# A change to a kernel

A Trainium2 kernel in raw Bass. Each change is traced through the code before it is run; then its result is given, and at the end why.

## The inputs

From the reference program:

~~~python
kernel_name = 'mk_gnn_preln_d1_gnn_r8_00ccca'
_drawn_inputs = setup_inputs
def setup_inputs(seed: int=0):
    np.random.seed(seed)
    _w = jnp.asarray
    def _rec_inputs():
        import jax
        import jax.numpy as jnp
        _gk = jax.random.key(seed)
        x = -0.0003713 + 1 * jax.random.normal(jax.random.fold_in(_gk, 1), (6250, 256), jnp.float32)
        _s = jax.random.randint(jax.random.fold_in(_gk, 2), (50000,), 0, 6250, jnp.int32)
        _d = jax.random.randint(jax.random.fold_in(_gk, 3), (50000,), 0, 6250, jnp.int32)
        _loop = jnp.arange(6250, dtype=jnp.int32)
        src = jnp.concatenate([_s, _d, _loop])
        dst = jnp.concatenate([_d, _s, _loop])
        _o = jnp.argsort(dst, stable=True)
        src = src[_o]
        dst = dst[_o]
        edge_attr_64 = -9.77346e-05 + 0.999888 * jax.random.normal(jax.random.fold_in(_gk, 12), (106250, 64), jnp.float32)
        return (x, src, dst, edge_attr_64)
    x, src, dst, edge_attr_64 = _rec_inputs()
    def _L0_gnn_setup():
        import jax, jax.numpy as jnp
        import numpy as np
        ALPHA = 0.2
        key = jax.random.key(seed)
        ks = jax.random.split(key, 6)
        N, E, F_IN, F_OUT, E_DIM = (6250, 100000, 256, 256, 64)
        h = jax.random.normal(ks[0], (N, F_IN), dtype=jnp.float32)
        e_feat = jax.random.normal(ks[1], (E, E_DIM), dtype=jnp.float32)
        W = jax.random.normal(ks[2], (F_OUT, F_IN), dtype=jnp.float32) * (1.0 / np.sqrt(F_IN))
        A = jax.random.normal(ks[3], (1, 2 * F_OUT + E_DIM), dtype=jnp.float32) * 0.05
        src = jax.random.randint(ks[4], (E,), 0, N, dtype=jnp.int32)
        dst = jax.random.randint(ks[5], (E,), 0, N, dtype=jnp.int32)
        return {'h': h, 'e_feat': e_feat, 'W': W, 'A': A, 'src': src, 'dst': dst}
    _L0_gnn_all = _L0_gnn_setup()
    _L0_gnn_in = {k: v for k, v in _L0_gnn_all.items() if k in ('W', 'A')}
    del _L0_gnn_all
    return {'x': x, 'src': src, 'dst': dst, 'edge_attr_64': edge_attr_64, 'L0_gnn_W': _L0_gnn_in['W'], 'L0_gnn_A': _L0_gnn_in['A']}
def setup_inputs(seed=0):
    import zlib
    import numpy as np
    out = dict(_drawn_inputs(seed))
    spreads = {}
    factors = {}
    for name, (base, spread) in spreads.items():
        noise = np.random.default_rng([zlib.crc32(name.encode()), seed]).standard_normal(out[name].shape)
        drawn = base * np.exp(spread * noise) if base else spread * noise
        out[name] = jnp.asarray(drawn.astype(out[name].dtype))
    for name, factor in factors.items():
        out[name] = (out[name] * factor).astype(out[name].dtype)
    return out
~~~

## The kernel

This version passes the check below. Parts that the changes do not touch are left out, as marked.

~~~python
from contextlib import ExitStack
import concourse.bass as bass
from concourse import mybir
from concourse.alu_op_type import AluOpType as ALU
ACT = mybir.ActivationFunctionType
F32 = mybir.dt.float32
BF16 = mybir.dt.bfloat16
I32 = mybir.dt.int32
I16 = mybir.dt.int16
AX = mybir.AxisListType
SLOPE = 0.2
EPS = 1e-5
BIG = 2.0 ** 100
TINY = 1e-30
UNROLL = 4
HALO = 64
SHARED = 6
PAD_NODE = 10 ** 6
def on_row(table, index_column):
    return dict(in_=table, in_offset=bass.IndirectOffsetOnAxis(ap=index_column, axis=0), out_offset=None)
# ... lines 21 to 23 left out
    def times(self, m, add=0):
        rest = m * self.c + add
        if self.i is None:
            return rest
        assert rest >= 0, "a wait's value stays above zero"
        return UNROLL * m * self.i + rest
    def turns(self, n, d=0):
        rest = (self.c + d) // n
        return rest if self.i is None else UNROLL // n * self.i + rest
    def plus(self, d):
        return Step(self.c + d, self.i)
def wait(engine, semaphore, value):
    if not isinstance(value, int) or value > 0:
        engine.wait_ge(semaphore, value)
def gnn_kernel(nc, x, src, dst, edge_attr, W, A, out):
    N, F = x.shape
    E, FE = edge_attr.shape
    PN = 125
    TN, EP = N // PN, E // PN
    WN = CH = 128
    NW, NC = -(-N // WN), -(-E // CH)
    LAST_N, LAST_E = N - WN * (NW - 1), E - CH * (NC - 1)
    assert N == TN * PN and E == EP * PN and F == 256
    KF = F // 128
# ... lines 48 to 54 stand in the diff
    assert ON_PE == 2 * NP
    ST = F + 3
# ... lines 57 to 73 stand in the diff
    d_line = nc.dram_tensor("d_line", (N,), F32).ap()
    with ExitStack() as top:
        def sb(name, shape, dt, where=top):
            return where.enter_context(nc.sbuf_tensor(name, shape, dt))
        def ps(name, shape, where=top):
            return where.enter_context(nc.psum_tensor(name, shape, F32))
        def sem(name, where=top):
            return where.enter_context(nc.semaphore(name))
# ... lines 82 to 85 left out
        src_all = sb("src_all", [CH, NB * G], I32)
        rel_all = sb("rel_all", [CH, NB * G], F32)
        flag = sb("flag", [1, 1], I32)
        ae_bc = sb("ae_bc", [CH, FE], F32)
# ... lines 90 to 98 stand in the diff
            hT = sb("hT", [128, NP, 2, KF, PN], F32, ctx)
            w_sb = sb("w_sb", [128, KF, F], F32, ctx)
            a_col = sb("a_col", [128, 2 * KF], F32, ctx)
            a_rep = sb("a_rep", [128, 2 * KF, PN], F32, ctx)
# ... lines 103 to 112 stand in the diff
            rows_f = sb("rows_f", [RB, 2, 10, CH], F32, ctx)
# ... lines 114 to 120 stand in the diff
            line = sb("line", [PN, EP + HALO], I32, ctx)
            line_f = sb("line_f", [PN, EP + HALO], F32, ctx)
            line16 = sb("line16", [PN, EP], I16, ctx)
            rise = sb("rise", [PN, 2, EP], F32, ctx)
            low = sb("low", [CH, 6], F32, ctx)
# ... lines 126 to 138 stand in the diff
            ident_made = sem("ident_made", ctx)
            uv_summed = sem("uv_summed", ctx)
            uv_kept = sem("uv_kept", ctx)
# ... lines 142 to 151 stand in the diff
            h_made = sem("h_made", ctx)
# ... lines 153 to 157 left out
            uv_bc_kept = sem("uv_bc_kept", ctx)
            dots_done = sem("dots_done", ctx)
            dots_made = sem("dots_made", ctx)
            s_kept = sem("s_kept", ctx)
            dots_free = sem("dots_free", ctx)
            table_out = sem("table_out", ctx)
            rows_in = [sem(f"rows_in{s}", ctx) for s in range(2)]
            rows_cast = [sem(f"rows_cast{s}", ctx) for s in range(2)]
            last_in = sem("last_in", ctx)
# ... lines 167 to 173 stand in the diff
            pads_out = sem("pads_out", ctx)
# ... lines 175 to 185 left out
            def steps(engine, one):
                for k in range(NS):
                    one(Step(k))
            with nc.Block() as block:
                @block.sync
                def _(sp):
                    def load(k):
                        for j in range(2):
                            t = NT * k + GRP * j
                            done = x_in[k][j]
                            for p, n in ((0, FRONT_P), (FRONT_P, PN - FRONT_P)):
                                sp.dma_start(x_all[p:p + n, t:t + GRP, :], x_tiles[p:p + n, t:t + GRP, :]).then_inc(done, 16)
                    def store(k):
                        sp.wait_ge(s_kept, k + 1)
                        sp.wait_ge(dots_made, ON_DVE * (k + 1))
                        sp.wait_ge(pool_dots, k + 1)
                        for p, n in ((0, FRONT_P), (FRONT_P, PN - FRONT_P)):
# ... lines 203 to 235 stand in the diff
                @block.gpsimd
                def _(pool):
                    nc.gpsimd.memset(ident[:], 0.0).then_inc(ident_made, 1)
# ... lines 239 to 257 stand in the diff
                        pool.wait_ge(h_made, NT * k + ON_PE + ON_POOL)
                        if k:
                            pool.wait_ge(pool_dots, k)
                        t = NT * k + ON_PE
                        nc.gpsimd.tensor_tensor(products[:], hs[:, t:t + ON_POOL, 0:F],
                                                uv_bc[:, 0:1, :].broadcast_to([PN, ON_POOL, F]), ALU.mult).then_inc(pool_product, 1)
                        for n, half in enumerate((128, 64, 32, 16, 8, 4, 2, 1)):
                            pool.wait_ge(pool_product, 8 * k + n + 1)
                            done, into = (pool_dots, hs[:, t:t + ON_POOL, S:S + 1]) if half == 1 else (
# ... lines 267 to 275 stand in the diff
                    pool.wait_ge(line16_made, 2)
# ... lines 277 to 284 stand in the diff
                    pe.wait_ge(weights_in, 48)
                    for f in range(KF):
                        for c in range(KF):
                            mm = nc.tensor.matmul(uv_ps[:, 2 * f:2 * f + 2], w_sb[:, c, 128 * f:128 * f + 128],
# ... lines 289 to 310 left out
                    def dots(k, q):
                        wait(pe, hT_kept, k.times(NP, q + 1))
                        if q == 0:
                            wait(pe, dots_free, k.times(1, 1))
                        for t in range(2):
                            for f in range(KF):
                                mm = nc.tensor.matmul(dots_ps[:, 2 * q + t, :], hT[:, q, t, f, :], uv_col[:, f, :],
                                                      start=(f == 0), stop=(f == KF - 1))
# ... lines 319 to 333 stand in the diff
                        dots(k, 0)
# ... lines 335 to 341 stand in the diff
                @block.scalar
                def _(act):
                    act.dma_start(w_sb[:], W.rearrange("(c p) i -> p c i", p=128)).then_inc(weights_in, 16)
                    act.dma_start(a_col[:], A[0, 0:2 * F].rearrange("(c p) -> p c", p=128), allow_slow_non_contiguous=True).then_inc(weights_in, 16)
                    act.dma_start(ae_bc[:], A[0, 2 * F:2 * F + FE].partition_broadcast(CH)).then_inc(weights_in, 16)
                    for s, ends in ((0, src_rows), (1, dst_rows)):
                        for p, n in ((0, RB_P), (RB_P, RB - RB_P)):
                            act.dma_start(listed[p:p + n, s], ends[p:p + n]).then_inc(rows_in[s], 16)
                    act.wait_ge(src_set, 1)
                    for given, into in ((src, src_all[0:LAST_E, NC - 1:NC]), (dst, last_i[:])):
# ... lines 352 to 358 stand in the diff
                            wait(act, shift_made, k.times(1, 1))
                        nc.scalar.activation(hs[:, NT * k.c + j, 0:F], x_all[:, bass.ds(k.times(NT, j), 1), :]
                                             .rearrange("p a f -> p (a f)"), ACT.Relu,
                                             bias=shift[:, h, j:j + 1], scale=rstd[:, h, j:j + 1]).then_inc(h_made, 1)
                    def move(k, q):
                        wait(act, h_turned, k.times(NP, q + 1))
                        nc.scalar.copy(hT[:, q].rearrange("p t f n -> p (t f n)"),
                                       turn_ps[:, q, 0:2 * KF * PN]).then_inc(hT_kept, 1)
                    def one(k):
                        for j in range(2, 8):
# ... lines 369 to 375 stand in the diff
                        if k.c + 1 < NS:
                            relu(k.plus(1), 0)
                            relu(k.plus(1), 1)
                        wait(act, dots_done, k.times(1, 1))
# ... lines 380 to 385 stand in the diff
                    root(Step(0))
                    act.wait_ge(hs_set, 1)
                    relu(Step(0), 0)
                    relu(Step(0), 1)
# ... lines 390 to 419 stand in the diff
                        dve.wait_ge(last_made, 1)
                        nc.vector.tensor_scalar(rel_all[0:LAST_E, NC:NC + 1], last_f[:], float(-WN * (NC // G)), None,
                                                ALU.add).then_inc(rows_kept, 1)
# ... lines 423 to 433 left out
                        for n, (m, a) in enumerate(((-1, -WN), (-1, 0), (1, 1 - WN), (1, 1 - 2 * WN), (-1, 0), (-1, 1))):
                            nc.vector.tensor_scalar(bad[:, n:n + 1], low[:, n:n + 1], float(m), float(a), ALU.mult,
# ... lines 436 to 514 stand in the diff
                    nc.vector.tensor_reduce(bad_row[:, 0:1], bad_ps, AX.X, ALU.max).then_inc(bads, 1)
# ... lines 516 to 520 left out
def sorted_path(nc, g):
    d_all, d3, node_id, iota, ae_bc, WT, ident, uv_bc, rows, hs, late_d = (g[k] for k in (
# ... lines 523 to 537 stand in the diff
    PER_WINDOW = len(chunk_list)
# ... lines 539 to 546 left out
    with ExitStack() as ctx:
        def sb(name, shape, dt):
            return ctx.enter_context(nc.sbuf_tensor(name, shape, dt))
        def ps(name, shape):
            return ctx.enter_context(nc.psum_tensor(name, shape, F32))
# ... lines 552 to 558 stand in the diff
# ... lines 559 to 567 left out
# ... lines 568 to 574 stand in the diff
        bwd = sb("bwd", [G, WIDE], F32)
# ... lines 576 to 600 left out
# ... lines 601 to 609 stand in the diff
# ... lines 610 to 642 left out
        def steps(engine, one):
            turns = (NW - 2) // UNROLL - 1
            for c in range(UNROLL):
                one(Step(c))
            with engine.Fori(0, turns) as i:
                for c in range(UNROLL):
                    one(Step(UNROLL + c, i))
            for c in range(UNROLL + UNROLL * turns, NW + 2):
                one(Step(c))
        def has(k, d, n):
            return k.i is not None or 0 <= k.c + d < n
        def window_rows(w):
# ... lines 655 to 664 stand in the diff
# ... lines 665 to 667 left out
        with nc.Block() as block:
            @block.sync
            def _(sp):
                def load(k):
# ... lines 672 to 677 left out
                    else:
                        sp.dma_start(ef[:, h, 0:FULL_CHUNKS], edge_attr[edges:edges + CH * FULL_CHUNKS, :].rearrange(
                            "(g p) c -> p g c", p=CH)).then_inc(loaded[h], 16)
# ... lines 681 to 690 stand in the diff
                        load(k.plus(2))
# ... lines 692 to 715 left out
            def _(pool):
                def one(k):
                    s = k.c % UNROLL
# ... lines 719 to 727 stand in the diff
# ... lines 728 to 817 left out
# ... lines 818 to 824 stand in the diff
                def one_hots(k):
                    h = k.c % 2
                    act.wait_ge(loaded[h], loads_to(k))
# ... lines 828 to 837 left out
                def one(k):
# ... lines 839 to 852 left out
# ... lines 853 to 860 stand in the diff
                    steps(act, one)
                if_sorted(act, body)
            @block.vector
            def _(dve):
# ... lines 865 to 900 left out
                def one(k):
# ... lines 902 to 951 left out
                    if has(k, -2, NW):
                        wait(dve, x_now_in[h], 16 * k.turns(2) + (0 if has(k, -1, NW) else 16))
                        dve.wait_ge(z_made, k.times(1, -1))
                        wait(dve, stored[h], 16 * k.turns(2, -2))
# ... lines 956 to 961 stand in the diff
# ... lines 962 to 991 left out
                    steps(dve, one)
# ... lines 993 to 999 stand in the diff
    with ExitStack() as ctx:
        def sb(name, shape, dt):
            return ctx.enter_context(nc.sbuf_tensor(name, shape, dt))
        def ps(name, shape):
            return ctx.enter_context(nc.psum_tensor(name, shape, F32))
        def sem(name):
            return ctx.enter_context(nc.semaphore(name))
        first = sb("first", [WN, 10, ST], F32)
        later = sb("later", [CH, CH], F32)
        ones = sb("g_ones", [CH, CH], F32)
# ... lines 1010 to 1020 left out
        row = sb("row", [CH, 2, CH], F32)
# ... lines 1022 to 1041 left out
        loaded = sem("g_loaded")
        gathered = sem("g_gathered")
        rows_turned = sem("g_rows_turned")
# ... lines 1045 to 1069 left out
        with nc.Block() as block:
            @block.sync
            def _(sp):
                def body():
# ... lines 1074 to 1079 left out
                    def load(c):
                        sp.dma_start(si[:], src[bass.ds(CH * c, CH)].rearrange("(p a) -> p a", a=1)).then_inc(loaded, 16)
                        sp.dma_start(di[:], dst[bass.ds(CH * c, CH)].rearrange("(p a) -> p a", a=1)).then_inc(loaded, 16)
                        sp.dma_start(ef[:], edge_attr[bass.ds(CH * c, CH), :]).then_inc(loaded, 16)
# ... lines 1084 to 1090 left out
                    with sp.Fori(0, NW) as w:
# ... lines 1092 to 1095 left out
                        sp.dma_start(out[bass.ds(WN * w, WN), :], ob[:]).then_inc(stored, 16)
                    sp.wait_ge(stored, 16 * NW + 16)
                if_unsorted(sp, body)
# ... lines 1099 to 1104 stand in the diff
                                            pattern=[[1, CH]], channel_multiplier=-1).then_inc(made, 1)
# ... lines 1106 to 1231 left out
~~~

## The check

Each version is built for the chip and then run in the instruction-level simulator with its race detector on. The run must end, and the outputs must be finite and agree with the reference within bounds. A version can fail by a data race, a semaphore race, a deadlock, NaN or inf, wrong values, a read of memory that it has not written, or a refusal by the build. The simulator fills memory that was never written with NaN and refuses most reads of bytes that still belong to an earlier tile. The race detector takes semaphore waits and drains, with what follows from them, as order. Queue order serves between TensorE's matmuls and transposes, except in the row-tile case below; on another engine it does not order a compute instruction's write after an earlier compute instruction's read, whatever the distance. It also counts as data races, when nothing orders them, two engines on one PSUM bank and 32-partition quadrant, reads included; two matmuls from different row tiles of one tiling mode into one bank and quadrant; and two Pool instructions in which different Q7 cores both read or both write the same 16 partitions, the cores being counted from each operand's start partition. A wait on an engine's compute instruction covers its earlier compute instructions. Most reads of SBUF or PSUM bytes last written under another tensor's name are refused, padding included.

## Change 1, to the kernel above

~~~diff
--- before.py
+++ after.py
@@ -48,7 +48,7 @@
     ONE, S, ROW = F, F + 1, F + 2
     NT, GRP = 10, 5
     NS = TN // NT
-    NP, ON_PE, ON_POOL = 2, 4, 2
+    NP, ON_PE, ON_POOL = 2, 4, 3
     ON_DVE = NT - ON_PE - ON_POOL
     FULL = 128
     FRONT_P = 112
@@ -57,17 +57,13 @@
     G = -(-NC // NW)
     NB = NW
     assert G * (NW - 1) < NC - 1 and NC <= G * NB - 1
-    FRONT = 192
-    PADDED = FRONT + CH * (NB * G - 2) + CH + HALO
-    BACK = PADDED - FRONT - E
-    BACK_ROWS = next(r for r in (16, 15, 14, 13, 12, 11, 10, 9, 8) if BACK % r == 0 and BACK // r + FRONT // 16 <= 256)
-    assert FRONT >= CH + HALO
+    WIDE = CH + 2 * HALO
+    FIRST = 5
     RB = (NC - 1) // 10
     assert NC == 10 * RB + 1
     src_rows = src[0:E - LAST_E].rearrange("(b c p) -> c b p", b=10, p=CH)
     dst_rows = dst[0:E - LAST_E].rearrange("(b c p) -> c b p", b=10, p=CH)
     RB_P = RB // 16 * 16
-    dst_pad = nc.dram_tensor("dst_pad", (PADDED,), I32).ap()
     dst16_pad = nc.dram_tensor("dst16_pad", (NB * G * CH,), I16).ap()
     table = nc.dram_tensor("node_table", (N, ROW), F32).ap()
     state = nc.dram_tensor("node_state", (N, ST), F32).ap()
@@ -90,9 +86,13 @@
         WT = sb("WT", [128, KF, F], F32)
         ident = sb("ident", [128, 128], F32)
         uv_bc = sb("uv_bc", [PN, 2, F], F32)
+        index = sb("index", [FULL, UNROLL, G], I32)
+        dst_wide = sb("dst_wide", [G, 2, WIDE], I32)
+        gathered = [sem(f"gathered{s}") for s in range(UNROLL)]
         rows = sb("gathered_rows", [FULL, UNROLL, G, ROW], F32)
         hs = rows[0:PN, 1:UNROLL].rearrange("p s g f -> p (s g) f")
         assert (UNROLL - 1) * G >= TN
+        wide_set = sem("wide_set")
         late_d = [NT * k + j for k in range(NS) for j in range(ON_PE, NT)]
         with ExitStack() as ctx:
             x_all = sb("x_all", [PN, TN, F], F32, ctx)
@@ -103,10 +103,12 @@
             ones = sb("ones", [128, PN], F32, ctx)
             uv_col = sb("uv_col", [128, KF, 2], F32, ctx)
             junk = sb("junk", [PN, 2, F], F32, ctx)
+            warm = sb("warm", [128, 1], F32, ctx)
             products = sb("products", [PN, ON_POOL, F], F32, ctx)
             stats = sb("stats", [PN, NT, 6], F32, ctx)
-            nt = {k: sb(f"nt_{k}", [PN, NT], F32, ctx) for k in (
-                "sum", "gap", "sq", "gap2", "sq_all", "var", "std", "inv", "ratio", "step")}
+            nt = {k: sb(f"nt_{k}", [PN, NT], F32, ctx)[:] for k in ("gap", "gap2", "sq_all", "ratio", "step")}
+            var = sb("var", [PN, 2, NT], F32, ctx)
+            std = sb("std", [PN, 2, NT], F32, ctx)
             rstd = sb("rstd", [PN, 2, NT], F32, ctx)
             shift = sb("shift", [PN, 2, NT], F32, ctx)
             listed = sb("listed", [RB, 2, 10, CH], I32, ctx)
@@ -114,7 +116,6 @@
             first_node = sb("first_node", [CH, NB, G], I32, ctx)
             node_i = sb("node_i", [WN, NW + 3], I32, ctx)
             iota_i = sb("iota_i", [CH, 3 * WN], I32, ctx)
-            pad_i = sb("pad_i", [16, 256], I32, ctx)
             pad_16 = sb("pad_16", [G, CH], I16, ctx)
             last_i = sb("last_i", [LAST_E, 1], I32, ctx)
             last_f = sb("last_f", [LAST_E, 1], F32, ctx)
@@ -126,13 +127,17 @@
             bad = sb("bad", [CH, 8], F32, ctx)
             bad_row = sb("bad_row", [1, 2], F32, ctx)
             turn_ps = ps("turn_ps", [128, NP + 1, 512], ctx)
+            norm_ps = ps("norm_ps", [PN, 512], ctx)
+            odd = norm_ps[:, 0:2 * NT].rearrange("p (t m) -> p t m", m=2)
+            nt.update({name: norm_ps[:, 2 * NT + NT * n:3 * NT + NT * n] for n, name in enumerate((
+                "sum0", "sum1", "sq", "inv"))})
             dots_ps = ps("dots_ps", [PN, ON_PE, 2], ctx)
             wt_ps = ps("wt_ps", [128, KF * F], ctx)
             uv_bc_ps = ps("uv_bc_ps", [128, 2, F], ctx)
             small_ps = ps("small_ps", [128, 512], ctx)
             uv_ps = small_ps[:, 0:2 * KF]
             bad_ps = small_ps[0:1, 128:128 + CH]
-            turned_rows = [turn_ps[:, NP, :], uv_bc_ps[:].rearrange("p s f -> p (s f)"), wt_ps[:], small_ps[:]]
+            turned_rows = [turn_ps[:, NP, :], wt_ps[:], small_ps[:]]
             weights_in = sem("weights_in", ctx)
             x_in = [[sem(f"x_in{k}{j}", ctx) for j in range(2)] for k in range(NS)]
             hs_set = sem("hs_set", ctx)
@@ -142,10 +147,13 @@
             wt_turned = sem("wt_turned", ctx)
             wt_kept = sem("wt_kept", ctx)
             src_kept = sem("src_kept", ctx)
-            chain = sem("chain", ctx)
+            sums_linked = sem("sums_linked", ctx)
+            roots_linked = sem("roots_linked", ctx)
+            index_made = sem("index_made", ctx)
             pool_product = sem("pool_product", ctx)
             pool_dots = sem("pool_dots", ctx)
             stat_done = sem("stat_done", ctx)
+            warmed = sem("warmed", ctx)
             var_made = sem("var_made", ctx)
             std_made = sem("std_made", ctx)
             shift_made = sem("shift_made", ctx)
@@ -167,7 +175,8 @@
             src_set = sem("src_set", ctx)
             last_made = sem("last_made", ctx)
             low_set = sem("low_set", ctx)
-            rows_turned = sem("rows_turned", ctx)
+            src_turned = sem("src_turned", ctx)
+            dst_turned = sem("dst_turned", ctx)
             rows_kept = sem("rows_kept", ctx)
             iotas = sem("iotas", ctx)
             pads_made = sem("pads_made", ctx)
@@ -203,33 +212,24 @@
                             sp.dma_start(table_tiles[p:p + n, NT * k:NT * k + NT, :],
                                          hs[p:p + n, NT * k:NT * k + NT, :]).then_inc(table_out, 16)
                     load(0)
-                    load(1)
-                    sp.wait_ge(weights_in, 48)
-                    for k in range(2, NS):
-                        load(k)
                     sp.wait_ge(line_set, 1)
                     for p, n in ((0, FRONT_P), (FRONT_P, PN - 1 - FRONT_P)):
                         sp.dma_start(line[p:p + n, :], bass.AP(tensor=dst.tensor, offset=dst.offset + EP * p,
                                                                ap=[[EP, n], [1, EP + HALO]])).then_inc(line_in, 16)
                     sp.dma_start(line[PN - 1:PN, 0:EP], dst[E - EP:E].rearrange("(p k) -> p k", p=1)).then_inc(line_in, 16)
+                    load(1)
+                    sp.wait_ge(weights_in, 48)
+                    for k in range(2, NS):
+                        load(k)
                     line_of = lambda a: a.rearrange("(p k) -> p k", p=PN)
-                    back = lambda a: a[FRONT + E:PADDED].rearrange("(p k) -> p k", p=BACK_ROWS)
-                    front = lambda a: a[0:FRONT].rearrange("(p k) -> p k", p=16)
-                    tenth = lambda a: a.rearrange("(p k) -> p k", p=10)
-                    sp.dma_start(tenth(dst_pad[FRONT:FRONT + E]), tenth(dst)).then_inc(pads_out, 16)
-                    sp.wait_ge(pads_made, 3)
-                    fc, bc = FRONT // 16, BACK // BACK_ROWS
-                    sp.dma_start(front(dst_pad), pad_i[:, 0:fc]).then_inc(pads_out, 16)
-                    sp.dma_start(back(dst_pad), pad_i[0:BACK_ROWS, fc:fc + bc]).then_inc(pads_out, 16)
+                    sp.wait_ge(pads_made, 1)
                     sp.dma_start(dst16_pad[0:CH].rearrange("(p k) -> p k", p=1), pad_16[0:1, :]).then_inc(pads_out, 16)
                     ends = NB * G * CH - CH - E
                     sp.dma_start(dst16_pad[CH + E:].rearrange("(p k) -> p k", p=2), pad_16[1:3, 0:ends // 2]).then_inc(pads_out, 16)
-                    store(0)
-                    store(1)
-                    sp.wait_ge(pads_out, 16 * 5)
+                    sp.wait_ge(pads_out, 32)
                     sp.wait_ge(line16_made, 1)
                     sp.dma_start(line_of(dst16_pad[CH:CH + E]), line16[:]).then_inc(line16_out, 16)
-                    for k in range(2, NS):
+                    for k in range(NS):
                         store(k)
                     sp.wait_ge(line16_out, 16)
                     sp.wait_ge(table_out, 32 * NS)
@@ -239,19 +239,16 @@
                     pool.wait_ge(ident_made, 1)
                     nc.gpsimd.affine_select(out=ident[:], in_=ident[:], compare_op=ALU.not_equal, fill=1.0, base=0,
                                             pattern=[[-1, 128]], channel_multiplier=1).then_inc(ident_made, 1)
-                    nc.gpsimd.memset(pad_i[:], PAD_NODE).then_inc(iotas, 1)
                     nc.gpsimd.memset(pad_16[:], -1).then_inc(pads_made, 1)
                     nc.gpsimd.memset(src_all[:, NC - 1:], 0).then_inc(src_set, 1)
-                    pool.wait_ge(iotas, 1)
-                    nc.gpsimd.memset(pad_i[:, 0:FRONT // 16], -PAD_NODE).then_inc(pads_made, 2)
                     nc.gpsimd.iota(first_node[:], pattern=[[WN, NB], [0, G]], base=0,
                                    channel_multiplier=0).then_inc(iotas, 1)
                     nc.gpsimd.iota(node_i[:], pattern=[[WN, NW + 3]], base=-WN, channel_multiplier=1).then_inc(iotas, 1)
                     nc.gpsimd.iota(iota_i[:], pattern=[[1, 3 * WN]], base=-WN, channel_multiplier=0).then_inc(iotas, 1)
-                    pool.wait_ge(iotas, 4)
+                    pool.wait_ge(iotas, 3)
                     nc.gpsimd.tensor_copy(node_id[:], node_i[:]).then_inc(iotas, 1)
                     nc.gpsimd.tensor_copy(iota[:], iota_i[:]).then_inc(iotas, 1)
-                    for s in range(2):
+                    def cast(s):
                         pool.wait_ge(rows_in[s], 32)
                         nc.gpsimd.tensor_copy(rows_f[:, s], listed[:, s]).then_inc(rows_cast[s], 1)
                     def dots(k):
@@ -267,9 +264,6 @@
                                 pool_product, products[:, :, 0:half])
                             nc.gpsimd.tensor_tensor(into, products[:, :, 0:half], products[:, :, half:2 * half],
                                                     ALU.add).then_inc(done, 1)
-                    pool.wait_ge(uv_bc_kept, 1)
-                    dots(0)
-                    dots(1)
                     pool.wait_ge(line_in, 48)
                     nc.gpsimd.tensor_copy(line16[:], line[:, 0:EP]).then_inc(line16_made, 1)
                     nc.gpsimd.tensor_copy(line_f[:], line[:]).then_inc(line16_made, 1)
@@ -277,8 +271,17 @@
                     nc.gpsimd.tensor_tensor(rise[:, 0], line_f[:, 1:EP + 1], line_f[:, 0:EP], ALU.subtract).then_inc(rises, 1)
                     nc.gpsimd.tensor_tensor(rise[:, 1], line_f[:, HALO:EP + HALO], line_f[:, 0:EP],
                                             ALU.subtract).then_inc(rises, 1)
+                    cast(0)
+                    pool.wait_ge(uv_bc_kept, 1)
+                    dots(0)
+                    dots(1)
+                    cast(1)
                     for k in range(2, NS):
                         dots(k)
+                    pool.wait_ge(table_out, 32 * NS)
+                    pool.wait_ge(index_made, 1)
+                    for j in range(FIRST):
+                        pool.indirect_dma_start(out=rows[:, 0, j, :], **on_row(table, index[:, 0, j:j + 1])).then_inc(gathered[0], 16)
                 @block.tensor
                 def _(pe):
                     pe.wait_ge(ident_made, 2)
@@ -319,15 +322,12 @@
                         if q == NP - 1:
                             mm.then_inc(dots_done, 1)
                     pe.wait_ge(uv_kept, 1)
-                    def turn_rows():
-                        pe.wait_ge(wt_kept, 1)
-                        pe.wait_ge(uv_bc_kept, 1)
-                        for q in range(4):
-                            pe.wait_ge(rows_cast[q // 2], 1)
-                            for b in range(5):
-                                mm = nc.tensor.transpose(turned_rows[q][0:CH, RB * b:RB * b + RB],
-                                                         rows_f[:, q // 2, 5 * (q % 2) + b, :], ident[0:RB, 0:RB])
-                            mm.then_inc(rows_turned, 1)
+                    def turn_rows(s, q, into):
+                        pe.wait_ge(rows_cast[s], 1)
+                        for b in range(5):
+                            mm = nc.tensor.transpose(into[0:CH, RB * b:RB * b + RB],
+                                                     rows_f[:, s, 5 * q + b, :], ident[0:RB, 0:RB])
+                        mm.then_inc(src_turned if s == 0 else dst_turned, 1)
                     def one(k):
                         turn(k, 0)
                         turn(k, 1)
@@ -335,7 +335,14 @@
                         dots(k, 1)
                     for k in range(NS):
                         if k == 2:
-                            turn_rows()
+                            turn_rows(0, 0, turned_rows[0])
+                        if k == 3:
+                            pe.wait_ge(wt_kept, 1)
+                            turn_rows(1, 0, turned_rows[1])
+                            turn_rows(1, 1, turned_rows[2])
+                        if k == 4:
+                            pe.wait_ge(src_kept, 1)
+                            turn_rows(0, 1, turned_rows[0])
                         one(Step(k))
                     pe.wait_ge(bads, 3)
                     nc.tensor.transpose(bad_ps, bad[:, 6:7], ident[0:CH, 0:CH]).then_inc(bad_turned, 1)
@@ -352,7 +359,7 @@
                         act.dma_start(into, given[E - LAST_E:E].rearrange("(p a) -> p a", a=1)).then_inc(last_in, 16)
                     def root(k):
                         wait(act, var_made, k.times(1, 1))
-                        nc.scalar.activation(nt["std"][:], nt["var"][:], ACT.Sqrt).then_inc(std_made, 1)
+                        nc.scalar.activation(std[:, k.c % 2], var[:, k.c % 2], ACT.Sqrt).then_inc(std_made, 1)
                     def relu(k, j):
                         h = k.c % 2
                         if j == 0:
@@ -369,7 +376,7 @@
                             relu(k, j)
                             if j in (3, 5):
                                 move(k, (j - 3) // 2)
-                            if j == 7 and k.c + 1 < NS:
+                            if j == (7 if k.c else 3) and k.c + 1 < NS:
                                 root(k.plus(1))
                         relu(k, 8)
                         relu(k, 9)
@@ -380,6 +387,7 @@
                         nc.scalar.copy(hs[:, NT * k.c:NT * k.c + ON_PE, S], dots_ps[:, :, 0]).then_inc(s_kept, 1)
                         nc.scalar.copy(d_all[:, bass.ds(k.times(NT), ON_PE)], dots_ps[:, :, 1]).then_inc(dots_free, 1)
                     act.wait_ge(ones_made, 1)
+                    nc.scalar.activation(warm[:], ones[:, 0:1], ACT.Sqrt).then_inc(warmed, 1)
                     act.wait_ge(weights_in, 48)
                     for c in range(2 * KF):
                         nc.scalar.mul(a_rep[:, c, :], ones[:], a_col[:, c:c + 1]).then_inc(a_rep_made, 1)
@@ -390,30 +398,36 @@
                     act.wait_ge(wt_turned, 1)
                     nc.scalar.copy(WT[:].rearrange("p a f -> p (a f)"), wt_ps[:]).then_inc(wt_kept, 1)
                     act.sem_inc(dots_free, 1)
-                    steps(act, one)
-                    for q in range(2):
-                        act.wait_ge(rows_turned, q + 1)
+                    def keep_src(q):
+                        act.wait_ge(src_turned, q + 1)
                         nc.scalar.copy(src_all[:, 5 * RB * q:5 * RB * (q + 1)],
-                                       turned_rows[q][0:CH, 0:5 * RB]).then_inc(src_kept, 1)
+                                       turned_rows[0][0:CH, 0:5 * RB]).then_inc(src_kept, 1)
+                    for k in range(NS):
+                        if k == 3:
+                            keep_src(0)
+                            act.wait_ge(src_kept, 1)
+                            for n in range(2):
+                                nc.scalar.copy(index[:, n, :], src_all[:, G * n:G * n + G]).then_inc(index_made, 1)
+                        one(Step(k))
+                    keep_src(1)
                 @block.vector
                 def _(dve):
-                    links = 9
                     def dot(k, j):
                         first = ON_PE + ON_POOL
                         wait(dve, h_made, k.times(NT, first + j + 1))
                         if ON_DVE * k.c + j >= 2:
                             wait(dve, dots_made, k.times(ON_DVE, j - 1))
                         t = NT * k.c + first + j
-                        nc.vector.tensor_tensor_reduce(junk[:, j % 2, :], hs[:, t, 0:F], uv_bc[:, 0, :],
+                        nc.vector.tensor_tensor_reduce(junk[:, (ON_DVE * k.c + j) % 2, :], hs[:, t, 0:F], uv_bc_ps[0:PN, 0, :],
                                                        1.0, 0.0, ALU.mult, ALU.add, hs[:, t, S:S + 1]).then_inc(dots_made, 1)
                     def edges():
                         dve.wait_ge(rows_kept, 1)
-                        dve.wait_ge(iotas, 2)
+                        dve.wait_ge(iotas, 1)
                         base = first_node[:].rearrange("p k g -> p (k g)")
                         for q in range(2):
-                            dve.wait_ge(rows_turned, 3 + q)
+                            dve.wait_ge(dst_turned, q + 1)
                             cols = slice(1 + 5 * RB * q, 1 + 5 * RB * (q + 1))
-                            nc.vector.tensor_tensor(rel_all[:, cols], turned_rows[2 + q][0:CH, 0:5 * RB], base[:, cols],
+                            nc.vector.tensor_tensor(rel_all[:, cols], turned_rows[1 + q][0:CH, 0:5 * RB], base[:, cols],
                                                     ALU.subtract).then_inc(rows_kept, 1)
                         dve.wait_ge(last_in, 32)
                         nc.vector.tensor_copy(last_f[:], last_i[:]).then_inc(last_made, 1)
@@ -436,79 +450,67 @@
                                                     ALU.add).then_inc(lows, 1)
                         dve.wait_ge(lows, 12)
                         nc.vector.tensor_reduce(bad[:, 6:7], bad[:, 0:6], AX.X, ALU.max).then_inc(bads, 3)
-                    def normal(k, dots_of=None):
-                        def between(n):
-                            if dots_of is not None and n < ON_DVE:
-                                dot(dots_of, n)
+                    def spread(k):
                         h = k.c % 2
+                        total = nt[f"sum{h}"]
                         for j in range(NT):
                             if j % GRP == 0:
                                 wait(dve, x_in[k.c][j // GRP], 32)
                             nc.vector.bn_stats(stats[:, j, :], x_all[:, bass.ds(k.times(NT, j), 1), :]
                                                .rearrange("p a f -> p (a f)")).then_inc(stat_done, 1)
                         wait(dve, stat_done, k.times(NT, NT))
-                        n = [0]
-                        def link(ins):
-                            ins().then_inc(chain, 1)
-                            n[0] += 1
-                            return n[0]
-                        def reads(link_number):
-                            wait(dve, chain, k.times(links, link_number))
-                        mean_e, sq_e, mean_o, sq_o = (stats[:, :, m] for m in (1, 2, 4, 5))
-                        gap = link(lambda: nc.vector.tensor_tensor(nt["gap"][:], mean_e, mean_o, ALU.subtract))
-                        link(lambda: nc.vector.tensor_tensor(nt["sum"][:], mean_e, mean_o, ALU.add))
-                        sq = link(lambda: nc.vector.tensor_tensor(nt["sq"][:], sq_e, sq_o, ALU.add))
-                        reads(gap)
-                        gap2 = link(lambda: nc.vector.tensor_tensor(nt["gap2"][:], nt["gap"][:], nt["gap"][:], ALU.mult))
-                        reads(gap2)
-                        sq_all = link(lambda: nc.vector.scalar_tensor_tensor(
-                            out=nt["sq_all"][:], in0=nt["gap2"][:], scalar=F / 4, in1=nt["sq"][:], op0=ALU.mult, op1=ALU.add))
-                        reads(sq_all)
-                        nc.vector.tensor_scalar(nt["var"][:], nt["sq_all"][:], 1.0 / F, EPS, ALU.mult,
-                                                ALU.add).then_inc(var_made, 1)
-                        between(0)
-                        between(1)
+                        nc.vector.tensor_copy(odd, stats[:, :, 4:6]).then_inc(sums_linked, 1)
+                        wait(dve, sums_linked, k.times(6, 1))
+                        mean_e, sq_e = (stats[:, :, m] for m in (1, 2))
+                        mean_o, sq_o = (odd[:, :, m] for m in range(2))
+                        nc.vector.tensor_tensor(nt["gap"], mean_e, mean_o, ALU.subtract).then_inc(sums_linked, 1)
+                        nc.vector.tensor_tensor(total, mean_e, mean_o, ALU.add).then_inc(sums_linked, 1)
+                        nc.vector.tensor_tensor(nt["sq"], sq_e, sq_o, ALU.add).then_inc(sums_linked, 1)
+                        wait(dve, sums_linked, k.times(6, 2))
+                        nc.vector.tensor_tensor(nt["gap2"], nt["gap"], nt["gap"], ALU.mult).then_inc(sums_linked, 1)
+                        wait(dve, sums_linked, k.times(6, 5))
+                        nc.vector.scalar_tensor_tensor(out=nt["sq_all"], in0=nt["gap2"], scalar=F / 4, in1=nt["sq"],
+                                                       op0=ALU.mult, op1=ALU.add).then_inc(sums_linked, 1)
+                        wait(dve, sums_linked, k.times(6, 6))
+                        nc.vector.tensor_scalar(var[:, h], nt["sq_all"], 1.0 / F, EPS, ALU.mult, ALU.add).then_inc(var_made, 1)
+                    def roots(k):
+                        h = k.c % 2
                         wait(dve, std_made, k.times(1, 1))
-                        inv = link(lambda: nc.vector.reciprocal(nt["inv"][:], nt["std"][:]))
-                        between(2)
-                        reads(inv)
-                        ratio = link(lambda: nc.vector.scalar_tensor_tensor(
-                            out=nt["ratio"][:], in0=nt["inv"][:], scalar=-0.5, in1=nt["var"][:], op0=ALU.mult, op1=ALU.mult))
-                        between(3)
-                        reads(ratio)
-                        step = link(lambda: nc.vector.tensor_tensor(nt["step"][:], nt["ratio"][:], nt["inv"][:], ALU.mult))
-                        between(4)
-                        reads(step)
-                        scale = link(lambda: nc.vector.scalar_tensor_tensor(
-                            out=rstd[:, h], in0=nt["step"][:], scalar=1.5, in1=nt["inv"][:], op0=ALU.add, op1=ALU.mult))
-                        between(5)
-                        reads(scale)
-                        nc.vector.scalar_tensor_tensor(out=shift[:, h], in0=nt["sum"][:], scalar=-0.5,
-                                                       in1=rstd[:, h], op0=ALU.mult,
-                                                       op1=ALU.mult).then_inc(shift_made, 1)
-                        assert n[0] == links
+                        nc.vector.reciprocal(nt["inv"], std[:, h]).then_inc(roots_linked, 1)
+                        wait(dve, roots_linked, k.times(4, 1))
+                        nc.vector.scalar_tensor_tensor(out=nt["ratio"], in0=nt["inv"], scalar=-0.5, in1=var[:, h],
+                                                       op0=ALU.mult, op1=ALU.mult).then_inc(roots_linked, 1)
+                        wait(dve, roots_linked, k.times(4, 2))
+                        nc.vector.tensor_tensor(nt["step"], nt["ratio"], nt["inv"], ALU.mult).then_inc(roots_linked, 1)
+                        wait(dve, roots_linked, k.times(4, 3))
+                        nc.vector.scalar_tensor_tensor(out=rstd[:, h], in0=nt["step"], scalar=1.5, in1=nt["inv"],
+                                                       op0=ALU.add, op1=ALU.mult).then_inc(roots_linked, 1)
+                        wait(dve, roots_linked, k.times(4, 4))
+                        nc.vector.scalar_tensor_tensor(out=shift[:, h], in0=nt[f"sum{h}"], scalar=-0.5, in1=rstd[:, h],
+                                                       op0=ALU.mult, op1=ALU.mult).then_inc(shift_made, 1)
                     nc.vector.memset(line[96:PN, EP:EP + HALO], PAD_NODE).then_inc(line_set, 1)
+                    nc.vector.memset(dst_wide[:, 0], -PAD_NODE).then_inc(wide_set, 1)
                     nc.vector.memset(hs[:, :, ONE], 1.0).then_inc(hs_set, 1)
                     nc.vector.memset(ones[:], 1.0).then_inc(ones_made, 1)
                     nc.vector.memset(low[:], 1.0).then_inc(low_set, 1)
                     nc.vector.memset(d3[:], 0.0).then_inc(d3_set, 1)
                     nc.vector.memset(rel_all[:], -float(PAD_NODE)).then_inc(rows_kept, 1)
-                    normal(Step(0))
+                    spread(Step(0))
+                    spread(Step(1))
+                    roots(Step(0))
                     dve.wait_ge(uv_summed, 1)
                     nc.vector.tensor_copy(uv_col[:].rearrange("p f s -> p (f s)"), uv_ps).then_inc(uv_kept, 1)
                     dve.wait_ge(uv_bc_summed, 1)
                     nc.vector.tensor_copy(uv_bc[:], uv_bc_ps[0:PN]).then_inc(uv_bc_kept, 1)
-                    dve.wait_ge(uv_bc_kept, 1)
-                    def one(k):
-                        if k.c + 1 < NS:
-                            normal(k.plus(1), k)
-                        else:
-                            for n in range(ON_DVE):
-                                dot(k, n)
+                    roots(Step(1))
                     for k in range(NS):
-                        if k == NS - 1:
-                            edges()
-                        one(Step(k))
+                        if k + 2 < NS:
+                            spread(Step(k + 2))
+                        for j in range(ON_DVE):
+                            dot(Step(k), j)
+                        if k + 2 < NS:
+                            roots(Step(k + 2))
+                    edges()
                     dve.wait_ge(dots_free, NS + 1)
                     dve.wait_ge(d3_set, 1)
                     dve.wait_ge(bad_turned, 1)
@@ -523,15 +525,15 @@
         "d_all", "d3", "node_id", "iota", "ae_bc", "WT", "ident", "uv_bc", "rows", "hs", "late_d"))
     x, d_line = g["x"], g["d_line"]
     src_all, rel_all, flag = (g[k] for k in ("src_all", "rel_all", "flag"))
-    table, dst_pad, dst16_pad = (g[k] for k in ("table", "dst_pad", "dst16_pad"))
+    table, dst, dst16_pad = (g[k] for k in ("table", "dst", "dst16_pad"))
+    index, dst_wide, gathered, wide_set, FIRST = (g[k] for k in ("index", "dst_wide", "gathered", "wide_set", "FIRST"))
     FRONT_P = g["FRONT_P"]
     edge_attr, out = (g[k] for k in ("edge_attr", "out"))
-    WN, CH, NW, NC, NB, G, F, FE, KF, ROW, S, FRONT = (g[k] for k in (
-        "WN", "CH", "NW", "NC", "NB", "G", "F", "FE", "KF", "ROW", "S", "FRONT"))
+    WN, CH, NW, NC, NB, G, F, FE, KF, ROW, S, WIDE = (g[k] for k in (
+        "WN", "CH", "NW", "NC", "NB", "G", "F", "FE", "KF", "ROW", "S", "WIDE"))
     N, E, PN, LAST_N, LAST_E = (g[k] for k in ("N", "E", "PN", "LAST_N", "LAST_E"))
     FULL_CHUNKS, IN_LAST = NC - 1 - G * (NW - 1), NC - G * (NW - 1)
     GE = G * CH
-    WIDE = CH + 2 * HALO
     LEFT, RIGHT = SHARED + 1, SHARED - 1
     chunk_list = ([(-1, G - RIGHT + b) for b in range(RIGHT)] + [(0, b) for b in range(G)]
                   + [(1, b) for b in range(LEFT)])
@@ -552,7 +554,6 @@
         def sem(name):
             return ctx.enter_context(nc.semaphore(name))
         FULL = 128
-        index = sb("index", [FULL, UNROLL, G], I32)
         product = sb("product", [PN, 2, F], F32)
         d_rows = sb("d_rows", [NW, WN], F32)
         rest = sb("rest", [WN, 2, NW], F32)
@@ -568,7 +569,6 @@
         d3_now = sb("d3_now", [WN, 2, 3, 3], BF16)
         id_now = sb("id_now", [WN, 2, 3], F32)
         d_dst = sb("d_dst", [CH, G], F32)
-        dst_wide = sb("dst_wide", [G, 2, WIDE], I32)
         fall = sb("fall", [G, WIDE - 1], F32)
         cut = sb("cut", [G, 2, WIDE - 1], F32)
         fwd = sb("fwd", [G, WIDE], F32)
@@ -601,9 +601,8 @@
         x_now_in = [sem(f"x_now_in{h}") for h in range(2)]
         loaded = [sem(f"loaded{h}") for h in range(2)]
         prepared = sem("prepared")
-        index_made = sem("index_made")
+        index_kept = sem("index_kept")
         d_rows_set = sem("d_rows_set")
-        gathered = [sem(f"gathered{s}") for s in range(UNROLL)]
         slot_free = sem("slot_free")
         ef_a_made = sem("ef_a_made")
         ee_made = sem("ee_made")
@@ -655,10 +654,18 @@
             if w.i is None and w.c == NW - 1:
                 return ((0, LAST_N // 16 * 16), (LAST_N // 16 * 16, LAST_N % 16))
             return ((0, WN),)
+        def ends(k):
+            at = [GE * k - CH - HALO + CH * g for g in range(G)]
+            cols = [(max(0, -a), min(WIDE, E - a)) for a in at]
+            whole = [g for g in range(G) if cols[g] == (0, WIDE)]
+            return [(whole[0], whole[-1] + 1, 0, WIDE)] + [
+                (g, g + 1, *cols[g]) for g in range(G) if g not in whole and cols[g][0] < cols[g][1]]
+        assert (NW - 1) % 2 == 0
         def loads_to(k):
+            more = 0 if k.c % 2 else len(ends(0)) - 1
             if k.i is None and k.c == NW - 1:
-                return 16 * (3 * k.turns(2, 2) + 1)
-            return 16 * 3 * k.turns(2, 2)
+                more += len(ends(NW - 1)) - 1 + 1
+            return 16 * (3 * k.turns(2, 2) + more)
         def if_sorted(engine, body):
             bad = engine.value_load(flag[0:1, 0:1], min_val=0, max_val=1)
             with engine.If(bad == 0):
@@ -681,10 +688,17 @@
                         sp.dma_start(ef[0:LAST_E, h, FULL_CHUNKS], edge_attr[E - LAST_E:E, :]).then_inc(loaded[h], 16)
                     sp.dma_start(dst_bc[:, h], dst16_pad[bass.ds(edges, GE)].partition_broadcast(128)
                                  ).then_inc(loaded[h], 16)
-                    sp.dma_start(dst_wide[:, h], wide_rows(dst_pad, k)).then_inc(loaded[h], 16)
-                def wide_rows(padded, k):
-                    at = padded[bass.ds(k.times(GE, FRONT - CH - HALO), (G - 1) * CH + WIDE)]
-                    return bass.AP(tensor=at.tensor, offset=at.offset, ap=[[CH, G], [1, WIDE]])
+                    if k.i is None and k.c in (0, NW - 1):
+                        sp.wait_ge(wide_set, 1 if k.c == 0 else 2)
+                        for g0, g1, c0, c1 in ends(k.c):
+                            at = GE * k.c - CH - HALO + CH * g0 + c0
+                            sp.dma_start(dst_wide[g0:g1, h, c0:c1],
+                                         bass.AP(tensor=dst.tensor, offset=dst.offset + at, ap=[[CH, g1 - g0], [1, c1 - c0]])
+                                         ).then_inc(loaded[h], 16)
+                    else:
+                        at = dst[bass.ds(k.times(GE, -CH - HALO), (G - 1) * CH + WIDE)]
+                        sp.dma_start(dst_wide[:, h], bass.AP(tensor=at.tensor, offset=at.offset, ap=[[CH, G], [1, WIDE]])
+                                     ).then_inc(loaded[h], 16)
                 def one(k):
                     h = k.c % 2
                     if has(k, 2, NB):
@@ -719,9 +733,9 @@
                     if not has(k, 0, NW):
                         return
                     wait(pool, slot_free, k.times(1, 1))
-                    wait(pool, index_made, k.times(1, 1))
+                    wait(pool, index_kept, k.times(1, -1))
                     pool.sem_inc(pool_at, 1)
-                    for j in range(G if has(k, 1, NW) else IN_LAST):
+                    for j in range(FIRST if k.i is None and k.c == 0 else 0, G if has(k, 1, NW) else IN_LAST):
                         pool.indirect_dma_start(out=rows[:, s, j, :],
                                                 **on_row(table, index[:, s, j:j + 1])).then_inc(gathered[s], 16)
                 def body():
@@ -818,7 +832,7 @@
             @block.scalar
             def _(act):
                 def indices(k):
-                    nc.scalar.copy(index[:, k.c % UNROLL, :], src_all[:, bass.ds(k.times(G), G)]).then_inc(index_made, 1)
+                    nc.scalar.copy(index[:, k.c % UNROLL, :], src_all[:, bass.ds(k.times(G), G)]).then_inc(index_kept, 1)
                 views = ((slice(0, GE), slice(0, GE), 1),
                          (slice(GE, GE + LEFT * CH), slice(0, LEFT * CH), 0),
                          (slice(GE + LEFT * CH, None), slice(GE - RIGHT * CH, GE), 2))
@@ -853,8 +867,6 @@
                     if has(k, 2, NB):
                         one_hots(k.plus(2))
                 def body():
-                    indices(Step(0))
-                    indices(Step(1))
                     act.wait_ge(one_set, 1)
                     one_hots(Step(0))
                     one_hots(Step(1))
@@ -956,6 +968,8 @@
                         nc.vector.tensor_tensor(o[:, h, :], z_ps[:], x_now[:, h, :], ALU.add).then_inc(o_made, 1)
                     if has(k, 1, NB):
                         edge_terms(k.plus(1))
+                    if k.i is None and k.c + 3 == NW - 1:
+                        nc.vector.memset(dst_wide[:, 1 - h], PAD_NODE).then_inc(wide_set, 1)
                 def body():
                     nc.vector.memset(one_col[:], 1.0).then_inc(one_set, 1)
                     nc.vector.tensor_copy(ae_ps[:], ae_bc[:]).then_inc(ae_kept, 1)
@@ -993,7 +1007,7 @@
                 if_sorted(dve, body)
 def general_path(nc, g):
     x, d_all, ae_bc, WT, ident, flag = (g[k] for k in ("x", "d_all", "ae_bc", "WT", "ident", "flag"))
-    uv_bc, hs, late_d = (g[k] for k in ("uv_bc", "hs", "late_d"))
+    uv_bc, hs, late_d, first_gathered, FIRST = (g[k] for k in ("uv_bc", "hs", "late_d", "gathered", "FIRST"))
     table, state, src, dst, edge_attr, out = (g[k] for k in ("table", "state", "src", "dst", "edge_attr", "out"))
     S, WN, CH, NW, NC, F, FE, KF, ROW, ST, N = (g[k] for k in ("S", "PN", "PN", "TN", "EP", "F", "FE", "KF", "ROW", "ST", "N"))
     DEN, MAX, DCOL = F, F + 1, F + 2
@@ -1099,6 +1113,7 @@
             @block.gpsimd
             def _(pool):
                 def body():
+                    pool.wait_ge(first_gathered[0], 16 * FIRST)
                     nc.gpsimd.memset(later[:], 1.0).then_inc(made, 1)
                     pool.wait_ge(made, 1)
                     nc.gpsimd.affine_select(out=later[:], in_=later[:], compare_op=ALU.is_gt, fill=0.0, base=0,
~~~

### Trace

**1. Inventory, in diff order.**
- `ON_POOL` goes 2 to 3, so `ON_DVE` is 3.
- `dst_pad`, `pad_i`, `FRONT` and `BACK` go; `WIDE` and `FIRST = 5` arrive.
- `index`, `dst_wide` and `gathered` move to the top scope, where `wide_set` is new.
- `warm`, double-buffered `var`/`std` and `norm_ps` (a new PSUM bank) appear. `turned_rows` loses `uv_bc_ps`.
- `chain` splits into `sums_linked` and `roots_linked`. `rows_turned` splits into `src_turned` and `dst_turned`.
- SP: line loads come earlier, pad stores shrink, all stores come later.
- Pool: iota counts change, `cast` and `dots` are reordered, five early gathers are added.
- PE: row transposes are spread over k = 2, 3, 4. ACT: early `root(1)`, `keep_src`, early `index`.
- DVE: `normal` becomes `spread` and `roots`; `dot` reads `uv_bc_ps`; `edges()` goes last.
- Sorted path: `ends`, `loads_to`, direct `dst` loads, a PAD memset, `index_kept`. General path: one new Pool wait.

**2. Constants.** N=6250, PN=125, TN=50, NS=5, E=106250, NW=49, NC=831, LAST_E=10, G=17, GE=2176, RB=83.

**3. PSUM space.** `turn_ps` takes 3 banks; `norm_ps`, `wt_ps`, `uv_bc_ps` and `small_ps` take one each; `dots_ps` takes one at most if padded. That is 8 banks, exactly the partition's 16 KiB. The printed top scope holds no PSUM tensor. It fits.

**4. SBUF space.** Phase one gains about 2 KiB for `dst_wide`, 1 KiB for `products` and 272 B for `index`, and drops `pad_i` (1 KiB) and several `nt` rows. The large tensors (`rows` 70176, `x_all` 51200, `listed` and `rows_f` 20480, the line group about 15800) with the rest come to roughly 192 KiB against the 208 KiB that the Trainium skill's SBUF page gives as usable. No problem.

**5. PSUM operands on VectorE.** Does any instruction take two tensor inputs from PSUM? The PSUM page says that the second would read as zeros. `gap`, `total` and `sq` each pair SBUF `stats` with PSUM `odd`. `gap2` is all SBUF. `sq_all` pairs SBUF `gap2` with PSUM `sq`. `ratio` is `inv` with SBUF `var`; `step` is SBUF `ratio` with `inv`; `rstd` is SBUF `step` with `inv`; `shift` is PSUM `sum` with SBUF `rstd`. `dot` pairs SBUF `hs` with `uv_bc_ps`. Each has one at most, and every write is fp32. Only VectorE touches `norm_ps`, so it has no bank conflict.

**6. `sums_linked`.** Six increments a step: copy 1, gap 2, total 3, sq 4, gap2 5, sq_all 6. The waits at 1, 2, 5 and 6 cover every operand; 5 covers `sq` (4). For k=1 the copy overwrites `odd`, whose readers lie under the step-0 wait for 5. `sq_all`'s last reader, the `var` write, precedes the next `bn_stats`, covered by the `stat_done` wait. The `sum{h}` reader in `shift` is covered likewise two steps on.

**7. `var`, `std`, `rstd`, `shift` across engines.** `spread(2)` overwrites `var[0]` after `roots(0)`, which waited `std_made` 1, so ACT's read is done; `ratio`'s read is covered by `roots_linked`. `roots(2)` overwrites `rstd[0]` and `shift[0]` after `std_made` 3. That comes from `root(2)` in ACT's `one(1)` at j=7, after every `relu(0, *)`. `root(1)` at j=3 of `one(0)` leads only to slot 1. `std[0]` is rewritten after `var_made` 3, which follows `roots(0)`. Closed.

**8. `dot`.** `junk` slot (3k+j)%2 with the wait for 3k+j-1 means that the user two back has finished. The dropped `uv_bc_kept` wait is unneeded: the read is of `uv_bc_ps`, guarded by `uv_bc_summed`, and the row transposes no longer write that bank.

**9. Row transposes.** At k=2 PE fills `turn_ps` bank 2; ACT reads it at k=3 after `src_turned` 1; PE reuses it at k=4 after `src_kept` 1; `keep_src(1)` waits for 2. `wt_ps` is guarded by `wt_kept`, `small_ps` by `uv_kept`. `bad_ps` in `small_ps` comes after `bads`, later than the DVE row read. 5·83 = 415 columns fit a bank.

**10. Is there a cycle?** PE at k=3 needs `cast(1)`, behind Pool `dots(1)`, which needs `h_made` 17 from ACT's `one(1)`. That needs PE only through steps 0 and 1. DVE `roots(2)` needs `root(2)` in `one(1)`, whose shift came from `roots(1)`, already issued. ACT's `root(1)` needs `spread(1)` and so `load(1)`, behind `line_set`, the first DVE instruction. SP's stores wait on `line16_made`, which Pool makes before any `dots`. No cycle.

**11. Counts on Pool and SP.** Iotas: three, then the wait for 3; `edges` needs `first_node`, the first. `pads_made` 1 and `pads_out` 32 match one memset and two DMAs. Pool products: eight increments a step, as waited.

**12. Early gathers.** `table_out` 160 covers ten stores; `index_made` 1 is `index[:, 0, :]`, from `src_all` columns 0–16, under `src_kept` 1. The target is slot 0, while `hs` is slots 1–3. The sorted path adds chunks 5–16, so `gathered[0]` gets 17 increments of 16. `index_kept`: k=2 waits 1, k=4 waits 3, with production starting at step 2. The ACT lines producing those are left out; slots 0 and 1 come from the earlier block. The general path waits 80 before Pool starts.

**13. `dst_wide` loads.** `ends(0)`: starts -192, -64, 64: columns 192–256, 64–256, then rows 2–16, three DMAs. `ends(48)`: starts 104256+128g; rows 0–13 are whole, 14 has 202 columns, 15 has 74, 16 none, three DMAs. Even-slot total: 5 + 23·3 + 6 = 80; `loads_to(48)` is 75+2+2+1 = 80, and `loads_to(0)` is 5. k=47 ends at 104384, within E. The front holds -PAD_NODE as before; slot 1 is always fully loaded.

**14. The back PAD memset.** It runs at k=45 on slot 0, after `edge_terms(46)`; the tail of `steps` covers 44–50 statically, so it runs once. SP `load(48)`, in its step 46, waits `wide_set` 2. Could a reader of chunk 46's `dst_wide` still be running? The readers in `edge_terms` are left out, so their internal waits are unseen. The printed order places the memset after that call, and nothing printed reads chunk 46's `dst_wide` later. The shown lines give no fault.

**15. Weighing.** No printed line yields a fault. The riskiest new access is the memset of `dst_wide[:, 1 - h]`, closed towards the loads by `sp.wait_ge(wide_set, 1 if k.c == 0 else 2)` and towards the earlier reads by its place after `edge_terms(k.plus(1))`. The forecast is a pass, with the remaining doubt there, as a race.

Verdict before the run: it passes the check (chance of passing: 73 in 100).

### Result

The version passed the check.

## Why change 1 passed

A near version failed with a data race:

~~~text
RaceCondition: Single-core race (core 0)
WRITE(junk) without proper synchronization with prior op WRITE(junk) which is DVE instruction #142, but this WRITE is only synchronized with DVE instructions through #141.
Prior Instruction I-745 : DVE TENSOR_TENSOR_REDUCE wait:S[dots_made]>=10 out=[dt.float32@junk_set:[[512, 125], [1, 256]], dt.float32@gathered_rows_set+14705:[[17544, 125], [1, 1]]] in=[dt.float32@gathered_rows_set+14448:[[17544, 125], [1, 256]], dt.float32@uv_bc_ps_set:[[512, 125], [1, 256]], 0, 1] isa_opcode=174 verify=True op_name=TENSOR_TENSOR_REDUCE rd1_en=True subdim=0 shape=CustomDveShape.TTSS imm2=0.0 row=1 perf_max=0 stateful=False 
[cut]
~~~

From that version to this one:

~~~diff
--- before.py
+++ after.py
@@ -419,5 +419,5 @@
                             wait(dve, dots_made, k.times(ON_DVE, j - 1))
                         t = NT * k.c + first + j
-                        nc.vector.tensor_tensor_reduce(junk[:, j % 2, :], hs[:, t, 0:F], uv_bc_ps[0:PN, 0, :],
+                        nc.vector.tensor_tensor_reduce(junk[:, (ON_DVE * k.c + j) % 2, :], hs[:, t, 0:F], uv_bc_ps[0:PN, 0, :],
                                                        1.0, 0.0, ALU.mult, ALU.add, hs[:, t, S:S + 1]).then_inc(dots_made, 1)
                     def edges():
~~~

The easiest place to break is `junk`, two slots shared by the `dot` calls. `ON_DVE` fell from 4 to 3. `dot` n = 3k+j waits `dots_made` for 3k+j-1, so by that wait only the `dot` two back is known done (`if ON_DVE * k.c + j >= 2:` starts it). Where no other wait stands between two successive `dot`s, the slot must therefore alternate, across a step boundary too. `junk[:, (ON_DVE * k.c + j) % 2, :]` does that.

The near version used `j % 2`: slots 0, 1, 0 in each step, so the last `dot` of step k and the first of k+1 both write slot 0. The message's prior instruction waits `S[dots_made]>=10`, hence n = 11: k=3, j=2. Its input offset fits t = 39: 4386 + 39·258 = 14448. The second writer is likely `dot` 12 (k=4, j=0), which waits for 11 and so covers #141, not #142.

The earlier boundaries are covered: `roots(Step(k + 2))` stands between them, and its waits on later VectorE instructions cover the earlier ones. After k=3 it is skipped, since 5 < 5 is false. With `ON_DVE` 4 in the original kernel, `j % 2` alternated across steps too.

The deciding rule comes from the check and the message: queue order on VectorE does not order these two writes. A chip was not run.

The trace in hindsight. The forecast was right. Step 8 decided it: "slot (3k+j)%2 with the wait for 3k+j-1" is the very line the near version lacks. One closure is false: step 15 says the memset is closed "towards the earlier reads by its place after `edge_terms(k.plus(1))`". Place closes nothing: on VectorE queue order does not order a write after an earlier read; a wait or an explicit drain must, and the waits inside `edge_terms` are left out. Step 14 had left this open, and the pass settles it for the simulator only. Steps 12 and 14 rest on left-out lines. Step 4's "roughly 192 KiB" is a guess, as its total cannot be formed from printed lines. The other counts recompute.

To carry over. When a change alters how many instructions per step share a rotating scratch buffer, recompute the slot sequence across the step boundary against the depth of the wait, including the last steps, where work between them drops out.
